# A change to a kernel

A Trainium2 kernel in raw Bass. Each change is traced through the code before it is run; then its result is given, and at the end why.

## The inputs

The reference program's inputs, by name, type and shape:

~~~text
x: float32 [3125, 256]
src: int32 [100000]
dst: int32 [100000]
edge_attr_64: float32 [100000, 64]
edge_type_16: int32 [100000]
edge_weight1: float32 [100000, 1]
L0_gnn_W1: float32 [320, 256]
L0_gnn_b1: float32 [256]
L0_gnn_W2: float32 [256, 256]
L0_gnn_b2: float32 [256]
L0_gnn_Wg: float32 [320, 256]
L0_gnn_bg: float32 [256]
L0_gnn_gamma: float32 [256]
L0_gnn_beta: float32 [256]
L0_mix_W_qk: float32 [2, 256, 256]
L0_mix_b_qk: float32 [2, 256]
L0_mix_W_v: float32 [256, 256]
L0_mix_b_v: float32 [256]
L0_mix_gamma: float32 [256]
L0_mix_beta: float32 [256]
L0_ffn_router_w: float32 [8, 256]
L0_ffn_w1: float32 [8, 256, 256]
L0_ffn_b1: float32 [8, 256]
L0_ffn_w2: float32 [8, 256, 256]
L0_ffn_b2: float32 [8, 256]
L1_gnn_weight: float32 [16, 256, 256]
L1_mix_Wq: float32 [256, 256]
L1_mix_Wkv: float32 [512, 256]
L1_mix_Wproj: float32 [256, 256]
L1_mix_bproj: float32 [256]
L1_ffn_W_gat: float32 [256, 16]
L1_ffn_att_src: float32 [4, 4]
L1_ffn_att_dst: float32 [4, 4]
L1_ffn_b_gat: float32 [16]
L1_ffn_ln_gamma: float32 [16]
L1_ffn_ln_beta: float32 [16]
L1_ffn_W1: float32 [4, 256, 512]
L1_ffn_b1: float32 [4, 512]
L1_ffn_W2: float32 [4, 512, 256]
L1_ffn_b2: float32 [4, 256]
L1_ffn_edge_index: int32 [2, 65536]
~~~

## The kernel

This version passes the check below. Parts that the changes do not touch are left out, as marked.

~~~python
import concourse.bass as bass
from concourse import mybir
from contextlib import ExitStack
F32, F32R, I32 = mybir.dt.float32, mybir.dt.float32r, mybir.dt.int32
ALU, ACT = mybir.AluOpType, mybir.ActivationFunctionType
AX = mybir.AxisListType
NODES, D, EDGES, DE = 3125, 256, 100000, 64
TP = 125
NT = NODES // TP
GROUP = 5
KB = D // 128
HALVES = ((0, 313), (313, 312))
GC = GROUP * TP
ET = 128
SUP = 4
ES = ET * SUP
NSUP = -(-EDGES // ES)
NET = NSUP * SUP
# ... lines 19 to 23 left out
AGGW = 2 * WRAP
# ... lines 25 to 27 left out
GH = 4
# ... lines 29 to 105 left out
def stage_norm(c, tag, groups):
    nc = c.nc
    ctx = ExitStack()
    with ctx:
# ... lines 110 to 122 left out
        who, seen = [], [0, 0]
# ... lines 124 to 165 left out
        with nc.Block() as block:
# ... lines 167 to 190 left out
            def _(dve):
# ... lines 192 to 197 left out
                step(dve.tensor_tensor(c.C[:, :, :], c.X[:, :, :], bc(mean[:, :], 2, D), ALU.subtract))
# ... lines 199 to 253 left out
                                pe.wait_ge(ev[e], t * nev[e] + nev[e] + n)
                            else:
                                e, n = who[max(j for j in range(len(groups)) if j % banks == i % banks)]
                                pe.wait_ge(ev[e], t * nev[e] + n)
                            for b in range(KB):
                                last = pe.matmul(c.ps[1 + i % banks][0:TP, 0:g["n"]], stage_t[:, u, b, :],
                                                 g["w"][:, b, :], start=(b == 0), stop=(b == KB - 1))
                            last.then_inc(prod, 1)
def stage_edges(c, tag, relational):
    nc = c.nc
    ctx = ExitStack()
    W = D if relational else 2 * D
    BODY = 2 * SUP
    NB = NET // BODY
    with ctx:
        def sb(name, shape, dt=F32):
            return c.sb(tag + name, shape, dt, ctx=ctx)
        base_i, base_f = sb("base_i", [128, NSUP], I32), sb("base_f", [128, NSUP])
        src_i, rel = sb("src_i", [128, NET], I32), sb("rel", [128, NET])
        dst_i, neg = sb("dst_i", [128, NET], I32), sb("neg", [128, NET])
        far, far_i, most = sb("far", [1, 1]), sb("far_i", [1, 1], I32), sb("most", [128, 1])
        idx = sb("idx", [128, 2, SUP], I32)
        G = c.big[:, KB * AGGW:KB * AGGW + 2 * SUP * W].rearrange("p (j q w) -> p j q w", j=2, q=SUP)
        near_hot = sb("near_hot", [128, 2, WIN])
        far_hot = c.big[:, KB * AGGW + 2 * SUP * 2 * D + 2 * ES:][:, 0:2 * FAR_WIN].rearrange("p (j n) -> p j n", j=2)
        wide_iota = c.big[:, KB * AGGW + 2 * SUP * 2 * D + 2 * ES + 2 * FAR_WIN:][:, 0:FAR_WIN]
        def window(s, j):
            if s is sems[0]:
                return WIN, near_hot, c.ps[6 + j].rearrange("p (b n) -> p b n", b=KB)[:, :, 0:WIN]
            return FAR_WIN, far_hot, c.psum[:, 6:6 + KB, 0:FAR_WIN]
        loads = [(base_i[:, :], c.i["dst_base"]), (src_i[:, :], c.i["src_t"]), (dst_i[:, :], c.i["dst_t"])]
        if relational:
            type_i, norm = sb("type_i", [128, NET], I32), sb("norm", [128, NET])
            loads += [(type_i[:, :], c.i["type_t"]), (norm[:, :], c.i["norm_t"])]
        else:
            wb_hi, wb_lo = sb("wb_hi", [128, W], F32R), sb("wb_lo", [128, W], F32R)
            w2_hi, w2_lo = sb("w2_hi", [128, KB, D], F32R), sb("w2_lo", [128, KB, D], F32R)
            b2_parts, two = sb("b2_parts", [128, D], F32R), sb("two", [128, 128], F32R)
            parts = sb("attr_parts", [128, 2, ES], F32R)
            attr = c.big[:, KB * AGGW + 2 * SUP * W:][:, 0:2 * ES].rearrange("p (j e) -> p j e", j=2)
            Z, gate = sb("Z", [128, 2, W]), sb("gate", [128, 2, D])
            hT_hi, hT_lo = sb("hT_hi", [128, 2, KB, 128], F32R), sb("hT_lo", [128, 2, KB, 128], F32R)
            msg = sb("msg", [128, 2, D])
            w2_in = Z[:, 0, :].rearrange("p (b n) -> p b n", b=KB)
            loads += [(Z[0:DE, 1, :], c.i["edge_w0"]), (Z[DE:2 * DE, 1, :], c.i["edge_w0"]), (w2_in, blocks(c.i["w2_0"])),
                      (gate[:, 0, :], c.i["b2_0"])]
        loaded, prep, maxed, turned, flag, zeroed, first_done, cut = (
            c.sem(tag + n) for n in ("loaded", "prep", "maxed", "max_turned", "flag", "zeroed", "first_done", "cut"))
        names = ("idx_ready", "G_in0", "G_in1", "hot_ready", "hot_used", "added", "attr_in0",
                 "attr_in1", "attr_rounded", "attr_ready", "z_ready", "zs_ready", "z_turned",
                 "h_rounded", "h_ready", "gate_ready", "core_ready", "msg_ready", "shifted")
        if relational:
            names = ("idx_ready", "G_in0", "G_in1", "hot_ready", "hot_used", "added", "shifted")
        sems = [{n: c.sem(f"{tag}{n}_{j}") for n in names} for j in range(2)]
        begun_adding, begun_gathering = c.sem(tag + "begun_adding"), c.sem(tag + "begun_gathering")
        table = c.table1 if relational else c.table0
        def loop(step):
            def whole(eng):
                for u in range(-3, BODY):
                    step(0, u)
                with eng.Fori(1, NB - 1) as k:
                    for u in range(BODY):
                        step(k, u)
                for u in range(BODY + 3):
                    step(NB - 1, u)
            return whole
        def at(k, u):
            k, u = k + u // BODY, u % BODY
            if isinstance(k, int) and not 0 <= k < NB:
                return None
            return k, u, k * BODY + u, k * 2 + u // SUP, u // SUP, u % SUP
        def sp_pass(sp, s, p):
            if not relational:
                with sp.Fori(0, NSUP // 2) as k:
                    for j in range(2):
                        sp.wait_ge(s["attr_ready"], p * NSUP + k * 2 + j + 1)
                        for half in range(2):
                            c.fence(sp)
                            sp.dma_start(attr[half * DE:(half + 1) * DE, j, :],
                                         c.i["attr_t"][:, bass.ds((k * 2 + j) * ES, ES)]).then_inc(s[f"attr_in{j}"], 16)
# ... lines 334 to 339 stand in the diff
                    else:
                        pool.wait_ge(s["zs_ready"], p * NET + (k * 2 + j) * SUP + SUP)
                    pool.sem_inc(begun_gathering, 1)
                    for q in range(SUP):
                        pool.indirect_dma_start(G[:, j, q, :], None, table,
                                                bass.IndirectOffsetOnAxis(idx[:, j, q:q + 1], 0)).then_inc(
                            s[f"G_in{j}"], 16)
        def pe_pass(pe, s, p):
            def edge_part(a):
                k, u, i, sp_, j, q = a
                if q == 0:
                    pe.wait_ge(s["attr_ready"], p * NSUP + sp_ + 3)
                pe.wait_ge(s["zs_ready"], p * NET + i + 2 * SUP - 1)
                tile = parts[:, j, q * ET:(q + 1) * ET]
                pe.matmul(c.ps[u % 2], tile, wb_hi[:, :], start=True, stop=False)
                pe.matmul(c.ps[u % 2], tile, wb_lo[:, :], start=False, stop=True).then_inc(s["z_ready"], 1)
            def turn(a):
                k, u, i, sp_, j, q = a
                pe.wait_ge(s["zs_ready"], p * NET + i + 2 * SUP + 1)
                pe.wait_ge(s["h_ready"], p * NET + i + 1)
                for b in range(KB):
                    last = pe.transpose(c.ps[2 + u % 2][:, b * 128:(b + 1) * 128], Z[:, u % 2, b * 128:(b + 1) * 128], c.ident[:, :])
                last.then_inc(s["z_turned"], 1)
            def core(a):
                k, u, i, sp_, j, q = a
                pe.wait_ge(s["h_ready"], p * NET + i + 3)
                pe.wait_ge(s["msg_ready"], p * NET + i + 1)
                pe.matmul(c.ps[4 + u % 2][:, 0:D], two[:, :], b2_parts[:, :], start=True, stop=False)
                for b in range(KB):
                    hi, lo = hT_hi[:, u % 2, b, :], hT_lo[:, u % 2, b, :]
                    for x, y in ((hi, w2_hi), (hi, w2_lo), (lo, w2_hi)):
                        last = pe.matmul(c.ps[4 + u % 2][:, 0:D], x, y[:, b, :], start=False, stop=b == KB - 1 and x is lo)
                last.then_inc(s["core_ready"], 1)
            def total(a):
                k, u, i, sp_, j, q = a
                pe.wait_ge(s["hot_ready"], p * NET + i + 1)
                if relational:
                    if q == 0:
                        pe.wait_ge(s[f"G_in{j}"], (p * (NSUP // 2) + k + 1) * 64)
                else:
                    pe.wait_ge(s["msg_ready"], p * NET + i + 3)
                if q == 0:
                    pe.wait_ge(s["added"], p * NSUP + sp_ + (1 if s is sems[0] else 2))
                _, onehot, acc = window(s, j)
                for b in range(KB):
                    lhs = G[:, j, q, b * 128:(b + 1) * 128] if relational else msg[:, u % 2, b * 128:(b + 1) * 128]
                    last = pe.matmul(acc[:, b, :], lhs, onehot[:, u % 2, :], start=q == 0 and (b == 0 or s is sems[1]),
                                     stop=q == SUP - 1, skip_group_check=True)
                last.then_inc(s["hot_used"], 1)
            def step(k, u):
                for ahead, part in ((1, turn), (-1 if relational else -2, total), (0, core), (3, edge_part)):
                    a = at(k, u + ahead)
                    if a and (part is total or not relational):
                        part(a)
            loop(step)(pe)
        def act_pass(act, s, p):
            def step(k, u):
                a = at(k, u + 1)
                if not a:
                    return
                k, u, i, sp_, j, q = a
                act.wait_ge(s["z_turned"], p * NET + i + 3)
                act.wait_ge(s["core_ready"], p * NET + i + 1)
                act.activation(hT_hi[:, u % 2, :, :].rearrange("p b n -> p (b n)"),
                               c.ps[2 + u % 2][:, 0:KB * 128], ACT.Relu).then_inc(s["h_rounded"], 1)
                act.wait_ge(s["zs_ready"], p * NET + i + 2 * SUP + 1)
                act.wait_ge(s["msg_ready"], p * NET + i + 1)
                act.activation(gate[:, u % 2, :], Z[:, u % 2, D:2 * D], ACT.Sigmoid).then_inc(s["gate_ready"], 1)
                if q == SUP - 1 and not (isinstance(k, int) and sp_ + 2 >= NSUP):
                    rounded(sp_ + 2, j, k + 1)
            def rounded(sup, j, k):
                act.wait_ge(s["z_ready"], p * NET + sup * SUP + SUP)
                act.wait_ge(s[f"attr_in{j}"], (p * (NSUP // 2) + k + 1) * 32)
                act.activation(parts[:, j, :], attr[:, j, :], ACT.Copy).then_inc(s["attr_rounded"], 1)
            if not relational:
                rounded(0, 0, 0)
                rounded(1, 1, 0)
                loop(step)(act)
        def dve_pass(dve, s, p):
            def indices(sup, j, uses):
                if relational and not (isinstance(uses, int) and uses == 0):
                    dve.wait_ge(s[f"G_in{j}"], (p * (NSUP // 2) + uses) * 64)
                c.fence(dve)
                dve.tensor_copy(idx[:, j, :], src_i[:, bass.ds(sup * SUP, SUP)]).then_inc(s["idx_ready"], 1)
            def whole_row(a):
                k, u, i, sp_, j, q = a
                dve.wait_ge(s["z_ready"], p * NET + i + 2 * SUP + 1)
                if q == 0:
                    dve.wait_ge(s[f"G_in{j}"], (p * (NSUP // 2) + k + 1) * 64)
                dve.wait_ge(s["z_turned"], p * NET + i + 1)
                dve.wait_ge(s["gate_ready"], p * NET + i + 1)
                dve.tensor_tensor(Z[:, u % 2, :], c.ps[u % 2], G[:, j, q, :], ALU.add).then_inc(s["zs_ready"], 1)
                if q == SUP - 1:
# ... lines 433 to 442 stand in the diff
                dve.wait_ge(s["core_ready"], p * NET + i + 1)
                dve.scalar_tensor_tensor(out=hT_lo[:, u % 2, :, :].rearrange("p b n -> p (b n)"),
                                         in0=c.ps[2 + u % 2][:, 0:KB * 128], scalar=0.0,
                                         in1=hT_hi[:, u % 2, :, :].rearrange("p b n -> p (b n)").bitcast(F32),
                                         op0=ALU.max, op1=ALU.subtract).then_inc(s["h_ready"], 1)
            def hot(a):
                k, u, i, sp_, j, q = a
                dve.wait_ge(s["hot_used"], p * NET + i + 1)
                width, onehot, _ = window(s, j)
                c.fence(dve)
                if relational:
                    dve.tensor_scalar(onehot[:, u % 2, :], wide_iota[:, 0:width], rel[:, bass.ds(i, 1)],
                                      norm[:, bass.ds(i, 1)], ALU.is_equal, ALU.mult).then_inc(s["hot_ready"], 1)
                else:
                    dve.tensor_scalar(onehot[:, u % 2, :], wide_iota[:, 0:width], rel[:, bass.ds(i, 1)], None,
                                      ALU.is_equal).then_inc(s["hot_ready"], 1)
            def message(a):
                k, u, i, sp_, j, q = a
                dve.wait_ge(s["gate_ready"], p * NET + i + 3)
                dve.wait_ge(s["core_ready"], p * NET + i + 3)
                dve.wait_ge(s["hot_used"], p * NET + i + 1)
                dve.tensor_tensor(msg[:, u % 2, :], c.ps[4 + u % 2][:, 0:D], gate[:, u % 2, :], ALU.mult).then_inc(
                    s["msg_ready"], 1)
            def add_window(a):
                k, u, i, sp_, j, q = a
                dve.wait_ge(s["hot_used"], p * NET + i + 3)
                dve.wait_ge(s["added"], p * NSUP + sp_ + 2)
                dve.sem_inc(begun_adding, 1)
                at_node = dve.value_load(base_i[0:1, bass.ds(sp_, 1)], min_val=0, max_val=NODES - 1)
                width, _, acc = window(s, j)
                cols = c.agg[:, :, bass.ds(at_node + (0 if s is sems[0] else WIN + p * FAR_WIN), width)]
                c.fence(dve)
                dve.tensor_tensor(cols, cols, acc, ALU.add).then_inc(s["added"], 1)
            def step(k, u):
                if relational:
                    a = at(k, u)
                    if a:
                        hot(a)
                        if a[5] == 0 and not (isinstance(a[0], int) and a[3] + 1 >= NSUP):
                            indices(a[3] + 1, 1 - a[4], a[0] + a[4])
                else:
                    for ahead, part in ((-1, message), (2, whole_row), (-1, hot), (1, hidden_lo)):
# ... lines 485 to 501 stand in the diff
            eng.wait_ge(flag, 1)
            more = eng.value_load(far_i[0:1, 0:1], min_val=0, max_val=1)
            with eng.If(more > 0):
                eng.wait_ge(first_done, 1)
                with eng.Fori(0, PASSES - 1) as p:
                    one(eng, sems[1], p)
        with nc.Block() as block:
            @block.sync
            def _(sp):
                for dst, src in loads:
                    sp.dma_start(dst, src).then_inc(loaded, 16)
# ... lines 513 to 518 stand in the diff
                for s in sems:
                    dve.sem_inc(s["added"], 2)
                    if not relational:
# ... lines 522 to 528 stand in the diff
                for n in range(FAR_WIN // 128):
                    do(dve.tensor_scalar(wide_iota[:, n * 128:(n + 1) * 128], c.iota[:, :], float(n * 128), None, ALU.add))
                do(dve.tensor_copy(base_f[:, :], base_i[:, :]))
                do(dve.tensor_copy(rel[:, :], dst_i[:, :]))
                rel3 = rel[:, :].rearrange("p (s q) -> p s q", q=SUP)
                do(dve.tensor_tensor(rel3, rel3, bc(base_f[:, :], 2, SUP), ALU.subtract))
                do(dve.tensor_scalar(neg[:, :], rel[:, :], 0.0, float(WRAP), ALU.is_lt, ALU.mult))
                do(dve.tensor_tensor(rel[:, :], rel[:, :], neg[:, :], ALU.add))
                if relational:
                    do(dve.tensor_scalar(neg[:, :], src_i[:, :], float(RELS), None, ALU.mult))
                    do(dve.tensor_tensor(src_i[:, :], neg[:, :], type_i[:, :], ALU.add))
                else:
                    for hi, lo, w in ((wb_hi[:, :], wb_lo[:, :], Z[:, 1, :]), (w2_hi[:, :, :], w2_lo[:, :, :], w2_in)):
                        do(dve.tensor_copy(hi, w))
                        do(dve.tensor_tensor(lo, w, hi.bitcast(F32), ALU.subtract))
                    do(dve.tensor_copy(b2_parts[:, :], gate[:, 0, :]))
                    low = b2_parts[32:64, :]
                    do(dve.tensor_tensor(low, gate[32:64, 0, :], low.bitcast(F32), ALU.subtract))
                    do(dve.memset(two[:, :].bitcast(F32), 0.0))
                    for row in (0, 32):
                        do(dve.memset(two[row:row + 1, :].bitcast(F32), 1.0))
                    dve.sem_inc(cut, 1)
                dve.tensor_reduce(most[:, :], rel[:, :], AX.X, ALU.max).then_inc(maxed, 1)
                dve.wait_ge(turned, 1)
                do(dve.tensor_reduce(far[:, :], c.ps[7][0:1, 0:128], AX.X, ALU.max))
                do(dve.tensor_scalar(far[:, :], far[:, :], float(WIN), None, ALU.is_ge))
                dve.tensor_copy(far_i[:, :], far[:, :]).then_inc(flag, 1)
                dve.wait_ge(zeroed, 1)
                def one(dve, s, p):
                    dve_pass(dve, s, p)
                    dve.wait_ge(s["added"], (p + 1) * NSUP + 2)
                    if s is sems[0]:
                        dve.sem_inc(first_done, 1)
                    dve.tensor_scalar(rel[:, :], rel[:, :], -float(WIN if s is sems[0] else FAR_WIN), None,
                                      ALU.add).then_inc(s["shifted"], 1)
                    dve.wait_ge(s["shifted"], p + 1)
                both(dve, one)
            @block.scalar
            def _(act):
                if not relational:
                    for s in sems:
                        act.sem_inc(s["gate_ready"], 2)
                    act.wait_ge(cut, 1)
                both(act, act_pass)
            @block.tensor
            def _(pe):
                for s in sems:
                    pe.sem_inc(s["hot_used"], 2)
                    if not relational:
                        pe.sem_inc(s["z_ready"], 2 * SUP)
                        pe.sem_inc(s["z_turned"], 2)
                        pe.sem_inc(s["core_ready"], 2)
                pe.wait_ge(maxed, 1)
                pe.transpose(c.ps[7][0:1, 0:128], most[:, :], c.ident[:, :]).then_inc(turned, 1)
                pe.wait_ge(loaded, 16 * len(loads))
                if not relational:
                    pe.wait_ge(cut, 1)
                both(pe, pe_pass)
def stage_context(c, tag, softmax):
    nc = c.nc
    ctx = ExitStack()
    with ctx:
        def sb(name, shape, dt=F32):
            return c.sb(tag + name, shape, dt, ctx=ctx)
        stage = sb("stage", [TP, GROUP, D])
        k_top, top = sb("k_top", [TP, D]), sb("top", [128, KB])
        diag, top_all = sb("diag", [128, KB, 128]), sb("top_all", [TP, D])
        lam, lam_sq = sb("lam", [128, KB, D]), sb("lam_sq", [128, KB, D])
        st = sb("stats", [128, 8, KB])
        gb, wqT, bq = sb("gb", [128, 2, KB]), sb("wqT", [128, KB, D]), sb("bq", [128, KB, TP])
        K, V1 = c.kv[:, :, 0:D], c.kv[:, :, D:2 * D + 1]
        tmp = c.big[0:TP, 12864:12864 + NT * D].rearrange("p (t d) -> p t d", t=NT)
        loaded, do_dve = c.sem(tag + "loaded"), c.sem(tag + "dve_step")
        top_ready, turned, diag_ready, spread = (c.sem(tag + n) for n in ("top", "turned", "diag", "spread"))
        low_ready, exp_ready, k_ready = (c.sem(tag + n) for n in ("low", "exp", "k_ready"))
        staged, unstaged, summed = (c.sem(tag + n) for n in ("staged", "unstaged", "summed"))
        var_ready, std_ready, bn_ready, mixed = (c.sem(tag + n) for n in ("var", "std", "bn", "mixed"))
        with nc.Block() as block:
            @block.sync
            def _(sp):
# ... lines 609 to 614 left out
            def _(dve):
                do = Chain(dve, do_dve)
                do(dve.memset(c.kv[:, :, 2 * D:2 * D + 2], 1.0))
                if softmax:
# ... lines 619 to 627 left out
                    dve.tensor_tensor(K, K, bc(top_all[:, :], 1, NT), ALU.subtract).then_inc(k_ready, 1)
# ... lines 629 to 635 left out
                if softmax:
# ... lines 637 to 642 left out
                    do(dve.tensor_tensor(lam[:, :, :], lam[:, :, :], bc(mean, 2, D), ALU.subtract))
# ... lines 644 to 718 left out
def stage_attend(c, tag):
    nc = c.nc
    ctx = ExitStack()
    N = HALVES[0][1]
    with ctx:
# ... lines 724 to 726 left out
        low, q = sb("low", [128, KB, N]), sb("q", [128, KB, N])
        inv, at = sb("inv", [128, KB, N]), sb("at", [128, KB, N])
        loaded = c.sem(tag + "loaded")
        q_in, low_ready, exp_ready, q_ready, ctx_ready, at_ready, out_ready, added, part = (
            c.sem(tag + n) for n in ("q_in", "low", "exp", "q_ready", "ctx", "at", "out", "added", "part"))
# ... lines 732 to 734 left out
        with nc.Block() as block:
# ... lines 736 to 741 left out
            def _(pe):
# ... lines 743 to 745 left out
                with pe.Fori(0, NT // GROUP) as k:
                    for i, col, n in steps(k):
# ... lines 748 to 761 left out
                        for b in range(KB):
                            for kb in range(KB):
                                last = pe.matmul(c.ps[6 + b][:, 0:n], wp[:, kb, b * 128:(b + 1) * 128], at[:, kb, 0:n],
# ... lines 765 to 767 left out
            def _(act):
                with act.Fori(0, NT // GROUP) as k:
                    for i, col, n in steps(k):
                        act.wait_ge(low_ready, i + 1)
                        act.activation(low[:, :, 0:n], low[:, :, 0:n], ACT.Exp).then_inc(exp_ready, 1)
            @block.vector
            def _(dve):
# ... lines 775 to 779 left out
                with dve.Fori(0, NT // GROUP) as k:
                    for i, col, n in steps(k):
                        dve.wait_ge(q_in, i + 1)
                        dve.tensor_scalar(low[:, :, 0:n], c.psum[:, 0:2, 0:n], 0.0, None, ALU.min).then_inc(low_ready, 1)
                        dve.wait_ge(exp_ready, i + 1)
                        dve.wait_ge(ctx_ready, i + 1)
                        dve.scalar_tensor_tensor(out=q[:, :, 0:n], in0=c.psum[:, 0:2, 0:n], scalar=0.0,
                                                 in1=low[:, :, 0:n], op0=ALU.max, op1=ALU.add).then_inc(q_ready, 1)
# ... lines 788 to 793 left out
                        dve.tensor_tensor(at[:, :, 0:n], c.psum[:, 2:4, 0:n], inv[:, :, 0:n], ALU.mult).then_inc(at_ready, 1)
# ... lines 795 to 801 left out
def stage_sum(c, tag, first):
    nc = c.nc
    ctx = ExitStack()
    with ctx:
# ... lines 806 to 812 left out
        with nc.Block() as block:
# ... lines 814 to 850 left out
            def _(dve):
# ... lines 852 to 867 left out
                if first:
# ... lines 869 to 871 left out
                    do(dve.tensor_tensor(c.C[:, :, :], c.C[:, :, :], bc(mean, 2, D), ALU.subtract))
# ... lines 873 to 903 left out
def stage_route(c, tag):
    nc = c.nc
    ctx = ExitStack()
    with ctx:
# ... lines 908 to 911 left out
        with nc.Block() as block:
# ... lines 913 to 917 left out
            def _(dve):
                do = Chain(dve, steps)
                do(dve.tensor_reduce(total[:, :], L, AX.X, ALU.max))
                dve.tensor_tensor(L, L, bc(total[:, :], 2, E0), ALU.subtract).then_inc(shifted, 1)
# ... lines 922 to 1053 left out
def stage_attention_router(c, tag):
# ... lines 1055 to 1057 left out
    BODY = 2 * SUP
    NB = GSUP // 2
    ROUNDS = 32
    with ctx:
# ... lines 1062 to 1069 left out
        low, high, mid = sb("low", [TP, NT, GH]), sb("high", [TP, NT, GH]), sb("mid", [TP, NT, GH])
# ... lines 1071 to 1075 left out
        S, T = sb("S", [128, 2, SUP, CH]), sb("T", [128, 2, SUP, 2 * GH])
        w, R = sb("w", [128, 2, SUP, GH]), sb("R", [128, 2, SUP, CH])
# ... lines 1078 to 1088 left out
        with nc.Block() as block:
# ... lines 1090 to 1098 left out
            def _(dve):
# ... lines 1100 to 1117 left out
                do(dve.tensor_copy(low[:, :, :], a_src))
# ... lines 1119 to 1140 left out
        def sums(mode, s):
# ... lines 1142 to 1165 left out
            def dve_pass(dve, p):
# ... lines 1167 to 1171 left out
                def logits(k, j):
# ... lines 1173 to 1184 left out
                    dve.tensor_tensor(w[:, j, :, :], w[:, j, :, :], m, ALU.subtract).then_inc(s["e_ready"], 1)
# ... lines 1186 to 1193 left out
                def hots(k, j):
                    for q in range(SUP):
                        i = p * GSUP * SUP + k * BODY + j * SUP + q
                        at = k * BODY + j * SUP + q
# ... lines 1198 to 1202 left out
                        dve.tensor_scalar(row_hot[:, q % 2, :], c.iota[:, 0:TP], hi[:, bass.ds(at, 1)], None,
                                          ALU.is_equal).then_inc(s["hot_ready"], 1)
                        c.fence(dve)
                        dve.scalar_tensor_tensor(out=spread[:, q % 2, :, :], in0=bc(c.iota[:, 0:NT], 2, CH),
                                                 scalar=lo[:, bass.ds(at, 1)], in1=bc(R[:, j, q, :], 1, NT),
# ... lines 1208 to 1246 left out
        with nc.Block() as block:
# ... lines 1248 to 1272 left out
            def _(dve):
                def work(dve):
                    step = c.sem(tag + "g_steps")
                    PER = 10
                    def halve(do):
                        do(dve.tensor_tensor(mid[:, :, :], high[:, :, :], low[:, :, :], ALU.subtract))
                        do(dve.scalar_tensor_tensor(out=mid[:, :, :], in0=mid[:, :, :], scalar=0.5, in1=low[:, :, :],
# ... lines 1280 to 1286 left out
                    with dve.Fori(0, ROUNDS) as p:
# ... lines 1288 to 1292 left out
                        do(dve.tensor_tensor(y4[:, :, :], mid[:, :, :], low[:, :, :], ALU.subtract))
                        do(dve.tensor_tensor(y4[:, :, :], y4[:, :, :], x4[:, :, :], ALU.mult))
                        do(dve.tensor_tensor(low[:, :, :], low[:, :, :], y4[:, :, :], ALU.add))
                        do(dve.tensor_scalar(x4[:, :, :], x4[:, :, :], -1.0, 1.0, ALU.mult, ALU.add))
                        do(dve.tensor_tensor(y4[:, :, :], mid[:, :, :], high[:, :, :], ALU.subtract))
# ... lines 1298 to 1314 left out
        with nc.Block() as block:
# ... lines 1316 to 1340 left out
            def _(dve):
# ... lines 1342 to 1346 left out
                dve.tensor_tensor(own[:, :, :], y4[:, :, :], m_dst, ALU.subtract).then_inc(own_in, 1)
# ... lines 1348 to 1360 left out
                do(dve.tensor_tensor(agg[:, :, :], agg[:, :, :], bc(mean, 2, 16), ALU.subtract))
# ... lines 1362 to 1373 left out
                dve.tensor_tensor(second, second, first, ALU.subtract).then_inc(e_in, 1)
# ... lines 1375 to 1434 left out
def prepare(i):
# ... lines 1436 to 1451 left out
    attr = np.zeros((DE, NET * ET), np.float32)
    attr[:, :EDGES] = i["edge_attr_64"].T
    a["attr_t"] = attr
# ... lines 1455 to 1492 left out
~~~

## The check

Each version is built for the chip and then run in the instruction-level simulator with its race detector on. The run must end, and the outputs must be finite and agree with the reference within bounds. A version can fail by a data race, a semaphore race, a deadlock, NaN or inf, wrong values, a read of memory that it has not written, or a refusal by the build. The simulator fills memory that was never written with NaN and refuses most reads of bytes that still belong to an earlier tile.

## Change 1, to the kernel above

~~~diff
--- before.py
+++ after.py
@@ -334,6 +334,11 @@
         def pool_pass(pool, s, p):
             with pool.Fori(0, NSUP // 2) as k:
                 for j in range(2):
+                    if not relational:
+                        pool.wait_ge(s["attr_rounded"], p * NSUP + k * 2 + j + 1)
+                        low = parts[DE:2 * DE, j, :]
+                        pool.tensor_tensor(low, attr[DE:2 * DE, j, :], low.bitcast(F32), ALU.subtract).then_inc(
+                            s["attr_ready"], 1)
                     pool.wait_ge(s["idx_ready"], p * NSUP + k * 2 + j + 1)
                     if relational:
                         pool.wait_ge(s["added"], p * NSUP + k * 2 + j + 1)
@@ -433,10 +438,6 @@
                     nxt = at(k, u + BODY)
                     if nxt and not (isinstance(k, int) and sp_ + 2 >= NSUP):
                         indices(sp_ + 2, j, k + 1)
-            def attr_lo(sup, j):
-                dve.wait_ge(s["attr_rounded"], p * NSUP + sup + 1)
-                dve.tensor_tensor(parts[DE:2 * DE, j, :], attr[DE:2 * DE, j, :], parts[DE:2 * DE, j, :].bitcast(F32),
-                                  ALU.subtract).then_inc(s["attr_ready"], 1)
             def hidden_lo(a):
                 k, u, i, sp_, j, q = a
                 dve.wait_ge(s["h_rounded"], p * NET + i + 1)
@@ -485,17 +486,12 @@
                         a = at(k, u + ahead)
                         if a:
                             part(a)
-                    a = at(k, u + 1)
-                    if a and a[5] == SUP - 1 and not (isinstance(a[0], int) and a[3] + 2 >= NSUP):
-                        attr_lo(a[3] + 2, a[4])
                 a = at(k, u - (2 if relational else 3))
                 if a and a[5] == SUP - 1:
                     add_window(a)
             indices(0, 0, 0)
             if not relational:
                 indices(1, 1, 0)
-                attr_lo(0, 0)
-                attr_lo(1, 1)
             loop(step)(dve)
         def both(eng, one):
             one(eng, sems[0], 0)
@@ -513,6 +509,9 @@
                 both(sp, sp_pass)
             @block.gpsimd
             def _(pool):
+                if not relational:
+                    for s in sems:
+                        pool.sem_inc(s["attr_ready"], 2)
                 both(pool, pool_pass)
             @block.vector
             def _(dve):
@@ -522,7 +521,6 @@
                         dve.sem_inc(s["zs_ready"], 2 * SUP)
                         dve.sem_inc(s["msg_ready"], 2)
                         dve.sem_inc(s["h_ready"], 2)
-                        dve.sem_inc(s["attr_ready"], 2)
                 dve.memset(c.agg, 0.0).then_inc(zeroed, 1)
                 dve.wait_ge(loaded, 16 * len(loads))
                 do = Chain(dve, prep)
~~~

### Trace

1. The hunks in order.
- `pool_pass`: for the non-relational stage, adds a wait on `attr_rounded` and a GpSimd `tensor_tensor` that rewrites `parts[64:128, j, :]` (F32R, 512 columns) from `attr[64:128, j, :]` and increments `attr_ready`.
- `dve_pass`: deletes `attr_lo`, with its wait on `attr_rounded` and its increment of `attr_ready`.
- `step`: deletes the in-loop call `attr_lo(a[3] + 2, a[4])` and the two prologue calls.
- GpSimd block: adds `pool.sem_inc(s["attr_ready"], 2)` for both semaphore sets.
- Vector block: deletes the same preset.

2. Constants. NSUP = ceil(100000/512) = 196, NET = 784, BODY = 8, NB = 98, DE = 64. Super `sup = 2k + j` holds tiles 4·sup to 4·sup+3. First pass, p = 0.

3. Counts of `attr_ready`. The preset gives 2, then one increment per super, 196 in all, as before (2 prologue calls plus 194 loop calls). SP waits for `sup + 1`, at most 196. PE waits for `sp_ + 3`, at most 198 = 2 + 196. `attr_rounded` gets 2 + 194 = 196 increments, and GpSimd waits at most for 196. All thresholds are reachable. The preset is issued on GpSimd ahead of its wait on `attr_rounded`, so it precedes every subtract. The semaphore has one incrementing engine.

4. Operands. All three operands lie in SBUF, so the ban on PSUM for GpSimd is not touched. They all start at partition 64 and cover 64 partitions by 512 elements. The output is F32R, written by GpSimd; the Trainium skill does not say whether GpSimd may write float32r from `tensor_tensor`, so this stays open as a build risk.

5. Who writes the bytes first? `attr[64:128, j]` is loaded by the SP DMA with `half = 1`. `rounded` waits `attr_in{j} >= (k + 1) * 32`, copies all of `attr[:, j, :]` to `parts[:, j, :]` and increments `attr_rounded`. GpSimd waits for `sup + 1` of those, so both inputs are written for that super.

6. Can the subtract overwrite `parts` under a PE read? `rounded(sup)` waits `z_ready >= sup*4 + 4`. With a preset of 8, that means 4·sup − 4 edge parts are finished, all tiles through super sup − 2, the previous user of slot j. The subtract follows `rounded`. PE reads super sup only after `attr_ready >= sup + 3`, which is sup + 1 subtracts. SP reloads slot j for super sup after `attr_ready >= sup + 1`, which is subtracts 0 to sup − 2. The next `rounded` on the slot waits for that DMA, hence for the subtract too. These counts assume GpSimd subtracts finish in order. The Trainium skill page "GPSIMD Engine Reference" warns that consecutive Pool instructions are no barrier between cores; subtract sup + 1 is issued after waits on `idx_ready` and `zs_ready` and touches the other slot, and each core works through its queue in order.

7. Is there a wait cycle? GpSimd's order per super is: wait `attr_rounded`, subtract, wait `idx_ready`, wait `zs_ready`, four gathers.
- Super 0: SP loads on the preset, ACT passes `cut` and `z_ready >= 4`, rounds, GpSimd subtracts (`attr_ready` = 3). `idx_ready >= 1` comes from `indices(0, 0, 0)`, `zs_ready >= 4` from the preset 8. Gathers issue.
- Super 1: `rounded(1, 1, 0)` needs `z_ready >= 8`, the preset. `attr_ready` = 4, `zs_ready >= 8` is met.
- Super 2: needs `attr_rounded >= 3`. ACT calls `rounded(2, 0, 1)` after tile 3, needing `z_turned >= 6` (turn of tile 3), `core_ready >= 4` (core of tile 1), `z_ready >= 12`, and the DMA allowed at `attr_ready >= 3`. In PE order, step u runs turn(u+1), total(u−2), core(u), edge_part(u+3). Turn(3) is in step 2; before it come edge parts 0 to 4, which belong to supers 0 and 1. Turn(3) needs `whole_row(3)`, which needs only `G_in0 >= 64`. Nothing depends on super 2.
- PE first needs super 2 at edge_part(8), step 5, `attr_ready >= 5`. GpSimd reaches that subtract after the gathers of super 1, already issued.

8. A middle trip, super 100. GpSimd arrives after the gathers of super 99, which needed `zs_ready >= 400` (whole rows through tile 391) and `indices(99)`, called after `whole_row(391)`. It then waits for `rounded(100)`, after ACT's tile 395. That needs turn(395), `whole_row(395)` and the gathers of super 98, issued earlier. DVE's step with `whole_row(395)` is u = 393; its earlier waits reach core(392) and total(390), which PE issues by step 392 or 393. PE blocks on super 100 only at edge_part(400), step 397, after turn(395) at step 394. The gathers of super 100 then need `zs_ready >= 404`, whole rows through 395, done. The chain only points backwards.

9. Last trips. ACT rounds super 195 after tile 775; the guard skips `sp_ + 2 >= 196`. GpSimd subtracts it and `attr_ready` reaches 198. In the far passes `sems[1]` starts at 2 and gains 196 per pass, matching `p * NSUP`. At p = 1, SP waits for 197, subtracts through super 194 of the earlier pass, and ACT waits `z_ready >= 788`, tiles through 779, the last users of slot 0.

10. Removed waits and DVE neighbours. DVE no longer waits on `attr_rounded`. Did that wait order a DVE access after an ACT access? `whole_row` rewrites `Z` after `gate_ready >= i + 1` and `z_turned >= i + 1`; `hidden_lo` waits on `h_rounded`; `message` waits on `gate_ready`. Each has its own wait. `attr_lo` stood between `hidden_lo` and `add_window`, and between `indices` and the loop. These touch `hT_lo`, `c.agg` and `idx`, no common bytes, and `add_window` and `indices` carry `c.fence(dve)`.

11. Which increments can meet a wait? PE's wait for `sup + 3` could be overshot only if subtract sup + 1 arrives first, from the same engine in order. Moving the increment could change what the waiters learn. PE formerly learnt DVE's progress through `attr_ready`; its PSUM bank `c.ps[u % 2]` is guarded separately by `zs_ready >= i + 7`, and `wb_hi` by `cut`. SP's DMA into `attr` follows ACT's read through the subtract. For `sems[1]`, `both` waits on `first_done` before any reuse of `attr` or `parts`. The body of `c.fence` is left out. On GpSimd the subtract shares no bytes with the gathers: `G` ends at offset KB·AGGW + 4096, where `attr` begins.

12. Values. The operation and operands are those of `attr_lo`: high part in rows 0 to 63, remainder in rows 64 to 127. The relational stage is unchanged, and `attr_ready` is not named there.

13. Weighing. No printed line gives a certain fault. The possible ones rank as a build refusal of the F32R output on GpSimd, then a semaphore complaint from the moved preset. The riskiest new access is the in-place rewrite of `parts[64:128, j, :]`, closed by `pool.wait_ge(s["attr_rounded"], ...)` before it and `pe.wait_ge(s["attr_ready"], p * NSUP + sp_ + 3)` after it. The version is expected to pass.

Verdict before the run: it passes the check (chance of passing: 77 in 100).

### Result

The version failed with a data race.

~~~text
RaceCondition: Serialization hazard (Pool instruction with Q7 core 0 reading SBUF partitions 64-79 then Pool instruction with Q7 core 4 reading SBUF partitions 64-79): the earlier instruction is Pool instruction #16 and engine Pool is only synchronized with Pool instructions through #15 when the current instruction issues; two Q7 cores both reading, or both writing, the same 16 SBUF partitions at the same time can corrupt data and hang the Pool engine (seen on trn2 hardware). Make the Pool engine wait for the earlier instruction's completion before it issues the current one.
Earlier instruction:
I-897 :  PL TensorTensor wait:S[e0_attr_rounded_0]>=R[Pool_tmp_894] out=[dt.float32r@e0_attr_parts_set+65536:[[1024, 64], [1, 512]]] in=[dt.float32@big_set+1392896:[[21504, 64], [1, 512]], dt.float32@e0_attr_parts_set+65536:[[1024, 64], [1, 512]]] op=AluOpType.subtract  update:S[e0_attr_ready_0]++1
Current instruction:
I-907 :  PL DMACopy out=[dt.float32@big_set+12544:[[21504, 128], [1, 512]]] in=[dt.float32@table0_set:[[512, 3125], [1, 512]], dt.int32@e0_idx_set:[[8, 128], [1, 1]], R[Pool_last_index_905]] queue=qPoolDynamic mode=Copy oob_is_err=True cce_op=AluOpType.bypass single_packet=False ant_dge_precooked=False  update:S[e0_G_in0_0]+=16
~~~

## Trying a fix

The earlier instruction, I-897, is the added `pool.tensor_tensor`; the current one, I-907, is the first gather after it. I-897's operands start at partition 64, and Q7 cores are counted from the operand's start, so core 0 reads partitions 64-79. The gather's `idx[:, j, q:q + 1]` starts at partition 0, so core 4 reads 64-79. The waits on `idx_ready` and `zs_ready` do not cover Pool instruction #16. A repair that keeps the subtract on GpSimd must order both directions, since the next subtract also follows these gathers, or give both instructions one core map. Both `attr` halves are loaded from the same `attr_t` columns, and both `Z` halves from `edge_w0`. The remainder can therefore stand in rows 0-63 and the rounded part in 64-127. That needs no waits. No other printed Pool compute instruction has this offset.

~~~diff
--- before.py
+++ after.py
@@ -337,6 +337,6 @@
                     if not relational:
                         pool.wait_ge(s["attr_rounded"], p * NSUP + k * 2 + j + 1)
-                        low = parts[DE:2 * DE, j, :]
-                        pool.tensor_tensor(low, attr[DE:2 * DE, j, :], low.bitcast(F32), ALU.subtract).then_inc(
+                        low = parts[0:DE, j, :]
+                        pool.tensor_tensor(low, attr[0:DE, j, :], low.bitcast(F32), ALU.subtract).then_inc(
                             s["attr_ready"], 1)
                     pool.wait_ge(s["idx_ready"], p * NSUP + k * 2 + j + 1)
~~~

With both operands starting at partition 0, cores 0 to 3 serve partitions 0-63 in the subtract and in the gather, so no two cores share a group in either direction. All counts and space stay the same. The halves have equal weights, so the product keeps its terms and only their rows swap. What remains is a complaint about `attr_ready`, whose order the first fault may have hidden; each core's in-order work makes that unlikely. Chance of passing: 85 in 100.

The patched version passed the check.

The run confirms that starting the subtract's operands at partition 0 removes the hazard, and that the swapped halves keep the values within bounds; the patched version was not run on a chip. The patch cures the fault without an added wait. The subtract stays on GpSimd, with the preset of `attr_ready`, so no part of the change is given up. The forecast complaint about `attr_ready` did not appear. The printed code shows no other place to mend.

## Why change 1 failed

The rule comes from the message: two Q7 cores must not both read, or both write, the same 16 SBUF partitions at once, even at different bytes. Before the change `pool_pass` issued no compute instruction, only the gathers, all with `idx` from partition 0, so each core kept to its own partitions. A chip would be exposed too: the message reports corruption and hangs on trn2 (not run here).

The trace in hindsight. Step 11 closed the deciding pair with "On GpSimd the subtract shares no bytes with the gathers". The offsets are right (12544 + 4096 = 16640), but disjoint bytes were assumed sufficient. Step 4 noted that the operands "all start at partition 64", yet no step set that against the start of `idx`.

Step 6 cited the no-barrier warning, applied it only to subtract against subtract, and dismissed it with "each core works through its queue in order", which orders no core against another. The printed `pool_pass` has no wait on `attr_ready` before the gathers, so step 13's "No printed line gives a certain fault" was false.

Step 7's "which needs only `G_in0 >= 64`" was false as well: `whole_row(3)` also waits for `z_ready >= 12`, `z_turned >= 4` and `gate_ready >= 4`. Beyond the presets these are edge parts 0 to 3, turns 0 and 1 and gates 0 and 1, so its conclusion that nothing depends on super 2 stands. Neither of step 13's two risks came true: the patched version keeps the F32R output on GpSimd and the moved preset, and it passed.

To carry over. When a compute instruction is moved onto GpSimd beside indirect DMAs or other Pool work, compare the start partitions of neighbouring Pool instructions. Where they differ and both read, or both write, overlapping partition ranges, look for a Pool wait that covers the earlier instruction's completion, or an explicit drain, even if the bytes are disjoint and both only read. Where the data allows it and the two share no bytes, giving both the same start partition removes the need for that wait.
